# A change to a kernel

A Trainium2 kernel in raw Bass. Each change is traced through the code before it is run; then its result is given, and at the end why.

## The inputs

From the reference program:

~~~python
kernel_name = 'mk_decoder_preln_d4_seqx_r4_55d34e'
~~~

The reference program's inputs, by name, type and shape:

~~~text
x: float32 [8, 100, 256]
ctx_1024: float32 [8, 361, 256]
ctxb_2048x8: float32 [8, 361, 8]
mask_Bx1x1xS2_if1: int32 [8, 1, 1, 361]
mask_BxSxS2_bk0: bool [8, 100, 361]
L0_attn_w_q: float32 [16, 64, 256]
L0_attn_w_k: float32 [16, 64, 256]
L0_attn_w_v: float32 [16, 64, 256]
L0_attn_w_o: float32 [1024, 256]
L0_xattn_Wq: float32 [256, 256]
L0_xattn_bq: float32 [256]
L0_xattn_Wk: float32 [256, 256]
L0_xattn_bk: float32 [256]
L0_xattn_Wv: float32 [256, 256]
L0_xattn_bv: float32 [256]
L0_xattn_Wo: float32 [256, 256]
L0_xattn_bo: float32 [256]
L0_ffn_Ws1: float32 [256, 128]
L0_ffn_Ws2: float32 [128, 256]
L0_ffn_W1: float32 [8, 256, 128]
L0_ffn_W2: float32 [8, 128, 256]
L0_ffn_Wr: float32 [256, 8]
L1_attn_Wq: float32 [256, 256]
L1_attn_bq: float32 [256]
L1_attn_Wk: float32 [256, 256]
L1_attn_bk: float32 [256]
L1_attn_Wv: float32 [256, 256]
L1_attn_bv: float32 [256]
L1_attn_Wo: float32 [256, 256]
L1_attn_bo: float32 [256]
L1_xattn_Wq: float32 [256, 256]
L1_xattn_bq: float32 [256]
L1_xattn_Wk: float32 [256, 256]
L1_xattn_bk: float32 [256]
L1_xattn_Wv: float32 [256, 256]
L1_xattn_bv: float32 [256]
L1_xattn_Wo: float32 [256, 256]
L1_xattn_bo: float32 [256]
L1_ffn_gate_w: float32 [256, 8]
L1_ffn_gate_b: float32 [8]
L1_ffn_w1: float32 [8, 256, 1024]
L1_ffn_b1: float32 [8, 1024]
L1_ffn_w2: float32 [8, 1024, 256]
L1_ffn_b2: float32 [8, 256]
L1_ffn_ws1: float32 [256, 1024]
L1_ffn_bs1: float32 [1024]
L1_ffn_ws2: float32 [1024, 256]
L1_ffn_bs2: float32 [256]
L2_attn_delta: float32 [256, 2, 1]
L2_attn_alpha: float32 [256, 2, 1]
L2_attn_beta: float32 [256, 2, 1]
L2_attn_gamma: float32 [256, 2]
L2_attn_omega: float32 [256]
L2_xattn_Wq: float32 [256, 256]
L2_xattn_Wkv: float32 [512, 256]
L2_xattn_Wout: float32 [256, 256]
L2_ffn_Wr: float32 [8, 256]
L2_ffn_W1: float32 [8, 256, 1024]
L2_ffn_W2: float32 [8, 1024, 256]
L3_attn_q_c: float32 [64, 256]
L3_attn_beta: float32 [16]
L3_attn_Wq: float32 [256, 256]
L3_attn_bq: float32 [256]
L3_attn_Wk: float32 [256, 256]
L3_attn_bk: float32 [256]
L3_attn_Wv: float32 [256, 256]
L3_attn_bv: float32 [256]
L3_attn_Wo: float32 [256, 256]
L3_attn_bo: float32 [256]
L3_xattn_Wq: float32 [256, 256]
L3_xattn_Wk: float32 [256, 256]
L3_xattn_Wv: float32 [256, 256]
L3_xattn_Wo: float32 [256, 256]
L3_xattn_bo: float32 [256]
L3_ffn_Wg: float32 [256, 256]
L3_ffn_bg: float32 [256]
L3_ffn_We: float32 [8, 256, 256]
L3_ffn_be: float32 [8, 256]
~~~

## The kernel

This version passes the check below. Parts that the changes do not touch are left out, as marked.

~~~python
from contextlib import ExitStack
import numpy as np
import concourse.bass as bass
from concourse import mybir
B, S, E = 8, 100, 256
P = 128
KC = E // P
SKV = 361
CH = 121
NCH = 3
PADKV = CH * NCH
LAST = SKV - CH * (NCH - 1)
# ... lines 13 to 92 left out
class RowTiles:
    def __init__(self, net, ctx, name):
        self.kt = ctx.enter_context(net.nc.sbuf_tensor(name + "_kt", [P, 2, B, KC, PADKV], F32))
        self.q4 = ctx.enter_context(net.nc.sbuf_tensor(name + "_q4", [P, 2, B, KC, S], F32))
class Ahead:
    KEYS = [("k", b, m) for b in range(B) for m in range(KC)]
    V_PARTS = ((0, 2), (2, NCH))
    def __init__(self, net, ctx):
        self.net = net
        self.kt = ctx.enter_context(net.nc.sbuf_tensor("ahead_kt", [P, B, KC, SKV], F32))
# ... lines 103 to 111 left out
    def project(self, pe, what, u):
        kind, b, i = what
        bank, ctxt = self.bank(u), self.net.context.tile
        if kind == "k":
            for k in range(KC):
                last = pe.matmul(bank[:, 0:SKV], self.wk[:, k, i * P:(i + 1) * P], ctxt[:, b, k, :], start=k == 0, stop=k == KC - 1)
            return last
        for c in range(*self.V_PARTS[i]):
            at = (c - self.V_PARTS[i][0]) * E
            rows = self.rows_of(c)
            for k in range(KC):
                last = pe.matmul(bank[0:rows, at:at + E], ctxt[:, b, k, c * CH:c * CH + rows], self.wv[:, k, :], start=k == 0, stop=k == KC - 1)
        return last
# ... lines 125 to 136 left out
class Soon:
# ... lines 138 to 141 left out
    def __init__(self, net, ctx):
        def sb(name, shape):
            return ctx.enter_context(net.nc.sbuf_tensor("soon_" + name, shape, F32))
# ... lines 145 to 172 left out
def l0_attn(net):
    nc, dram = net.nc, net.dram
    H, D = 16, 64
    HD = H * D
    MC = HD // P
    PAIRS = B // 2
    OCTETS = 2 * B
    PS = 2 * S
    J = MC // 2
    HALF = HD // 2
    order = [("xt", 0, 0)]
    order += [(w, 0, i) for w in "qk" for i in (0, 1)]
    early, late = {}, {}
    for o in range(OCTETS):
# ... lines 187 to 203 left out
        order += first + second
    order.append(("out", B - 1, 1))
    unit = {what: u for u, what in enumerate(order)}
    RING = 3
    with ExitStack() as ctx:
        def sb(name, shape, dt=F32):
            return ctx.enter_context(nc.sbuf_tensor("l0a_" + name, shape, dt))
# ... lines 211 to 215 left out
        qt, kt = sb("qt", [P, 2, MC, PS]), sb("kt", [P, 2, MC, PS])
# ... lines 217 to 223 left out
        sem = {n: net.sem("l0a_" + n) for n in (
            "x0_loaded", "x1_loaded", "ident_loaded", "qk0_loaded", "qk1_loaded", "causal_loaded", "wv_loaded", "wo_loaded",
            "var_ready", "std_ready", "xn_ready", "unit_psum", "unit0_free", "unit1_free", "unit2_free",
            "s_psum", "s_taken", "s_ready", "e_ready", "p_ready", "pt_psum", "pt_ready", "y_psum", "y_ready")}
# ... lines 228 to 234 left out
        with nc.Block() as block:
# ... lines 236 to 249 left out
            def _(pe):
                def project(what):
                    kind, n, i = what
                    u = unit[what]
                    out = ring[u % RING]
                    if u >= RING:
                        pe.wait_ge(unit_free[u % RING], u // RING)
                    if kind == "xt":
                        if n == 0:
                            pe.wait_ge(sem["ident_loaded"], 16)
                        pe.wait_ge(sem["xn_ready"], n + 1)
                        for k in range(KC):
                            for a in range(2):
                                last = pe.transpose(out[:, (2 * k + a) * S:(2 * k + a + 1) * S], xn[:, n % 2, a, k * P:(k + 1) * P], net.ident[0:S, 0:S])
                    elif kind in "qk":
                        w = wq if kind == "q" else wk
                        if n == 0 and kind == "q" and i in (0, 2):
                            pe.wait_ge(sem["qk0_loaded" if i == 0 else "qk1_loaded"], 32)
                        if kind == "q" and i == 0:
                            wait_read(pe, ("xt", n, 0))
                        for j in range(2):
                            m = 2 * i + j
                            for k in range(KC):
                                last = pe.matmul(out[:, j * PS:(j + 1) * PS], w[:, k, m * P:(m + 1) * P], xt[:, n % 2, k, :],
                                                 start=k == 0, stop=k == KC - 1)
                    elif kind == "v":
                        if n == 0 and i == 0:
                            pe.wait_ge(sem["wv_loaded"], 16)
                        for k in range(KC):
                            last = pe.matmul(out[0:S, :], xt[:, n // 2 % 2, k, n % 2 * S:(n % 2 + 1) * S], wv[:, k, i * HALF:(i + 1) * HALF],
                                             start=k == 0, stop=k == KC - 1)
                    elif kind == "out":
                        if n == 0:
                            pe.wait_ge(sem["wo_loaded"], 16)
                        for m in range(i * J, MC):
                            if m % J == 0:
                                pe.wait_ge(sem["y_ready"], 2 * n + m // J + 1)
                            last = pe.matmul(out[0:S, 0:E], yt[:, n % 2, m, :], wo[:, m, :], start=m == 0, stop=m == MC - 1)
                    last.then_inc(sem["unit_psum"], 1)
                def score(o):
# ... lines 290 to 297 left out
                    for j in range(J):
                        for r in range(2):
                            last = pe.matmul(scored[:, r, j * S:(j + 1) * S], qt[r * D:(r + 1) * D, b // 2 % 2, p * J + j, cols],
# ... lines 301 to 325 left out
                for what in order[0:5]:
                    project(what)
                for o in range(OCTETS):
# ... lines 329 to 331 left out
                    for what in early[o]:
                        project(what)
                    if o >= 1:
                        weigh(o - 1)
                    for what in late[o]:
                        project(what)
# ... lines 338 to 344 left out
                project(order[-1])
            @block.scalar
            def _(act):
                def copy(what):
# ... lines 349 to 353 left out
                    elif kind in "qk":
                        dst, src = (qt if kind == "q" else kt)[:, n % 2, 2 * i:2 * i + 2, :].rearrange("p m s -> p (m s)"), src[:, 0:2 * PS]
# ... lines 356 to 369 left out
                for n, (b0, b1) in enumerate(((0, 2), (2, B))):
                    act.wait_ge(sem["var_ready"], n + 1)
                    act.activation(net.std[:, b0:b1], net.std[:, b0:b1], ACT.Sqrt).then_inc(sem["std_ready"], 1)
                    if n == 0:
                        for what in order[0:3]:
                            copy(what)
                act.preload_act_table(ACT.Exp)
                for what in order[3:5]:
# ... lines 378 to 396 left out
            def _(pool):
                pool.memset(net.tiles.q4[:], 0.0)
# ... lines 399 to 459 left out
def cross_attn16(net, name, rope=False, biases=False, key_mask=False, fresh=False, spread=False):
    nc, dram = net.nc, net.dram
    H, D, V, Q = 16, 16, 32, 4
    W = D + 1
    NQ = H // Q
    QUADS = B * NQ
    SCALE = D ** -0.5
    R = 32
# ... lines 468 to 470 left out
    HALF = B // 2
    COLS = HALF * S
    GROUPS = tuple((b, b + 2) for b in range(0, B, 2)) if spread else ((0, 2), (2, 4), (4, B))
    ctxt = None if fresh else net.context.tile
    kt, q4 = net.tiles.kt, net.tiles.q4
    with ExitStack() as ctx:
        def sb(n, shape, dt=F32):
            return ctx.enter_context(nc.sbuf_tensor(name + "_" + n, shape, dt))
        wk, wv, wq, wo = (None if fresh and n in ("wk", "wv") else sb(n, [P, KC, E]) for n in ("wk", "wv", "wq", "wo"))
        kd = None if spread else net.given.kd if fresh else sb("kd", [P, B, KC, PADKV])
        both = sb("both", [P, 2 * B * KC * S])
        xt = both[:, 0:B * KC * S].rearrange("p (k b s) -> p k b s", k=KC, b=B)
        qt = both[:, B * KC * S:2 * B * KC * S].rearrange("p (b k s) -> p b k s", k=KC, b=B)
        sums = both[:].rearrange("p (b g s) -> p b g s", b=B, g=NQ)
        if biases:
# ... lines 486 to 497 left out
        pt = sb("pt", [P, 3 * 2 * KC * COLS] if rope else [P, 2 * Q * NCH * S])
        if rope:
            with_cos, with_sin, moved = (pt[:, i * 2 * KC * COLS:(i + 1) * 2 * KC * COLS].rearrange("p (u m s) -> p u m s", u=2, m=KC) for i in range(3))
        pt = pt[0:CH, 0:2 * Q * NCH * S].rearrange("p (h c s) -> p h c s", h=2 * Q, c=NCH)
        q2 = sb("q2", [P, 2, S])
        v1 = net.soon.v1 if spread else net.given.v1 if fresh else sb("v1", [CH, B, NCH, H * W + V - W])
# ... lines 504 to 508 left out
        sem = {n: net.sem(name + "_" + n) for n in (
            "wk_loaded", "wv_loaded", "wq_loaded", "wo_loaded", "rope_loaded", "words_loaded", "row_loaded",
            "var_ready", "std_ready", "ones_ready", "q4_clear", "kt_clear", "mask_ready", "mask_stored", "valid_ready",
            "unit_psum", "unit0_free", "unit1_free", "unit2_free", "unit3_free", "xn_ready", "xt_ready", "some_ready", "moved", "rotated",
            "v_psum", "v_ready", "k_ready", "q_ready", "kt0_spread", "kt1_spread", "kt2_spread", "q0_spread", "q1_spread",
# ... lines 514 to 517 left out
        kt_spread = net.soon.kt_spread if spread else [sem[f"kt{i}_spread"] for i in range(len(GROUPS))]
        q_spread = [sem[f"q{i}_spread"] for i in range(2)]
        kt_pool = [sem[f"kt{i}_pool"] for i in range(3)]
        q_pool = [sem[f"q{i}_pool"] for i in range(2)]
        t_psum = (sem["t_even"], sem["t_odd"])
        v_free = sem["v_ready"]
        wide = net.wide
        scored = (net.turned[:, 0, :], net.turned[:, 1, :], net.summed[:, 0, :], net.summed[:, 1, :])
        v_bank = (net.turned, net.summed)
        SPREAD = 16 * (P // D) // (1 if fresh else 2)
        order = []
        for t in range(B):
            if not fresh:
# ... lines 531 to 538 stand in the diff
        UNITS = len(order)
        def freed(bank):
            return sum(u % 4 == bank for u in range(UNITS))
        def rows_of(c):
            return CH if c < NCH - 1 else LAST
        turns_of = []
        for t in range(B):
            turns_of.append(("k", t))
            if t in (2, 3):
                turns_of.append(("q", t - 2))
        place_of = {what: n for n, what in enumerate(turns_of)}
# ... lines 550 to 554 left out
        with nc.Block() as block:
            @block.sync
            def _(sp):
                if not fresh:
                    load_weights(sp, net, [(wk[:], dram[name + "_wk"])] + ([(bk[:], dram[name + "_bk"])] if biases else []), sem["wk_loaded"])
                if rope:
                    load_weights(sp, net, [(cos[:], dram["rope_cos"]), (sin[:], dram["rope_sin"])], sem["rope_loaded"])
                if not fresh:
                    load_weights(sp, net, [(wv[:], dram[name + "_wv"])] + ([(bv[:], dram[name + "_bv"] if rope else dram[name + "_bv"].partition_broadcast(P))] if biases else []),
# ... lines 564 to 566 left out
                load_weights(sp, net, [(wq[:], dram[name + "_wq"])] + ([(bq[:], dram[name + "_bq"])] if biases else []), sem["wq_loaded"])
                if not fresh:
                    load_weights(sp, net, [(q4[W::R], dram["mask_on" if key_mask else "mask_off"])], sem["row_loaded"])
                load_weights(sp, net, [(wo[:], dram[name + "_wo"])] + ([(bo[:], dram[name + "_bo"].partition_broadcast(S))] if bo is not None else []), sem["wo_loaded"])
                if key_mask:
                    sp.wait_ge(sem["mask_ready"], 1)
                    sp.dma_start(dram_mask, maskrow[:]).then_inc(sem["mask_stored"], 16)
                    sp.wait_ge(sem["mask_stored"], 16)
                    for jj in range(2):
                        sp.dma_start(kt[W::R, jj], dram_mask.partition_broadcast(Q)).then_inc(sem["mask_spread"], 16)
                def spread_queries(half):
# ... lines 578 to 584 stand in the diff
                    b0, b1 = GROUPS[group]
                    if fresh:
                        sp.wait_ge(sem["kt_clear"], b1 // 2)
                    else:
                        sp.wait_ge(sem["kt_clear"], 1)
                        sp.wait_ge(sem["k_ready"], KC * b1)
                    for j in range(0, P // D, 1 if fresh else 2):
                        to = R * (j % Q) + 1
                        sp.dma_start(kt[to:to + D, j // Q, b0:b1], kd[j * D:(j + 1) * D, b0:b1]).then_inc(kt_spread[group], 16)
                if not spread:
                    spread_keys(0)
                spread_queries(0)
                if not spread:
                    spread_keys(1)
                spread_queries(1)
                if not spread:
                    spread_keys(2)
            @block.tensor
            def _(pe):
                keep_busy(pe, net, 18 if fresh else 12)
                def project(what):
                    u = unit[what]
                    kind, b, m = what
                    bank = wide[:, u % 4, :]
                    if u >= 4:
                        pe.wait_ge(unit_free[u % 4], u // 4)
                    if kind == "k":
                        for k in range(KC):
                            last = pe.matmul(bank[:, 0:SKV], wk[:, k, m * P:(m + 1) * P], ctxt[:, b, k, :], start=k == 0, stop=k == KC - 1)
                    elif kind == "some":
                        pe.wait_ge(sem["valid_ready"], 1)
                        last = pe.matmul(bank[:, 0:B * NCH], ones[:], valid[:], start=True, stop=True)
                    elif kind == "x":
                        pe.wait_ge(sem["xn_ready"], 2 * b + 2)
                        for c in range(2):
                            for k in range(KC):
                                last = pe.transpose(bank[:, (2 * k + c) * S:(2 * k + c + 1) * S], xn[:, 2 * b + c, k * P:(k + 1) * P], net.ident[0:S, 0:S])
                    else:
                        pe.wait_ge(sem["xt_ready"], 2 * b + 2)
                        for k in range(KC):
                            last = pe.matmul(bank[:, 0:COLS], wq[:, k, m * P:(m + 1) * P],
                                             xt[:, k, b * HALF:(b + 1) * HALF, :].rearrange("p b s -> p (b s)"), start=k == 0, stop=k == KC - 1)
                    last.then_inc(sem["unit_psum"], 1)
# ... lines 628 to 630 left out
                    for c in range(NCH):
                        bank = v_bank[c // 2][0:rows_of(c), b % 2, (c % 2) * E:(c % 2 + 1) * E]
                        for k in range(KC):
                            last = pe.matmul(bank, ctxt[:, b, k, c * CH:c * CH + rows_of(c)], wv[:, k, :], start=k == 0, stop=k == KC - 1)
                    last.then_inc(sem["v_psum"], 1)
                def score(n, pair):
                    b, g = n // NQ, n % NQ
                    if pair == 0 and g == 0:
                        for group, (b0, _) in enumerate(GROUPS):
                            if b == b0:
                                pe.wait_ge(kt_spread[group], SPREAD)
# ... lines 642 to 650 stand in the diff
                        pe.matmul(wide[0:S, i, 0:SKV], q4[R * i:R * (i + 1), g % 2, b, g // 2, :], kt[R * i:R * (i + 1), g % 2, b, g // 2, 0:SKV],
                                  start=True, stop=True).then_inc(sem["s_psum"], 1)
                def turn_maxima(n):
                    pe.wait_ge(sem["m_ready"], 2 * n + 2)
                    pe.transpose(wide[:, 2, LOW:LOW + S], mx[:, n % 2, :], net.ident[0:S, 0:S]).then_inc(sem["mt_psum"], 1)
                def score_by_key(n, turns):
                    b, g = n // NQ, n % NQ
                    pe.wait_ge(sem["q2_ready"], n + 1)
                    if n >= 1:
                        pe.wait_ge(sem["p_ready"], Q * (n - 1) + turns[-1] + 1)
                    for c in range(NCH):
                        for j in turns:
                            i = TURN[j]
                            last = pe.matmul(scored[j][0:CH, c * S:(c + 1) * S], kt[R * i:R * (i + 1), g % 2, b, g // 2, c * CH:(c + 1) * CH],
                                             q2[R * i:R * (i + 1), n % 2, :], start=True, stop=True)
                            if c == NCH - 1:
                                last.then_inc(t_psum[j % 2], 1)
                def weigh(n):
                    b, g = n // NQ, n % NQ
                    pe.wait_ge(sem["p_ready"], min(Q * (n + 1) + 1, Q * QUADS))
                    if n >= 1:
                        pe.wait_ge(sem["sums_ready"], n)
                    for c in range(NCH):
                        for j in range(Q):
                            i = TURN[j]
                            last = pe.matmul(scored[0][i * V:(i + 1) * V, LOW:LOW + S], v1[0:rows_of(c), b, c, (Q * g + i) * W:(Q * g + i) * W + V],
                                             pt[0:rows_of(c), (Q * n + j) % 8, c, :], start=c == 0, stop=c == NCH - 1)
# ... lines 678 to 701 left out
                def project_context():
                    pe.wait_ge(sem["wk_loaded"], 32 if biases else 16)
                    for t in range(B):
                        net.context.wait(pe, t)
                        for m in range(KC):
                            project(("k", t, m))
                        if t == 1:
                            pe.wait_ge(sem["wv_loaded"], 32 if biases else 16)
                            values(0)
                        if t == 1:
                            values(1)
                            if key_mask:
                                project(("some", 0, 0))
                            for a in range(HALF):
                                project(("x", a, 0))
                        if 2 <= t < B - 1:
                            values(t)
                        if t in (2, 3):
                            if t == 2:
                                pe.wait_ge(sem["wq_loaded"], 32 if biases else 16)
# ... lines 722 to 731 stand in the diff
                    project_context()
                for bank in range(4):
                    pe.wait_ge(unit_free[bank], freed(bank))
                if key_mask:
                    pe.wait_ge(sem["mask_spread"], 32)
                if not fresh:
                    pe.wait_ge(sem["row_loaded"], 16)
                score(0, 0)
                score(0, 1)
                if not fresh:
                    values(B - 1)
                score(1, 0)
                if not fresh:
# ... lines 745 to 767 left out
            def _(act):
# ... lines 769 to 772 left out
                def keys(b, m):
                    u = unit["k", b, m]
                    act.wait_ge(sem["unit_psum"], u + 1)
                    if biases:
# ... lines 777 to 791 left out
                for t in range(B):
                    if rope and t == 1:
                        values(0)
                    if not rope and not fresh:
                        for m in range(KC):
                            keys(t, m)
                    if t == 1:
                        if rope:
                            values(1)
                        for a in range(HALF):
# ... lines 802 to 807 stand in the diff
                        act.wait_ge(t_psum[j % 2], h // 2 + 1)
                        if n >= 2:
                            act.wait_ge(sem["w_psum"], n - 1)
                        act.activation(pt[:, h % 8], scored[j][0:CH, 0:NCH * S].rearrange("s (c t) -> s c t", c=NCH), ACT.Exp).then_inc(sem["p_ready"], 1)
                def copy_yt(b):
                    act.wait_ge(sem["yt_psum"], b + 1)
                    if b >= 2:
                        act.wait_ge(sem["out_psum"], b - 1)
                    if rope:
                        for k in range(KC):
# ... lines 818 to 837 left out
            def _(pool):
# ... lines 839 to 843 left out
                if not spread:
                    if fresh:
# ... lines 846 to 850 left out
                if fresh:
# ... lines 852 to 854 left out
                if fresh:
                    pool.wait_ge(sem["xn_ready"], B)
                    pool.memset(q4[:], 0.0)
                    pool.drain().then_inc(sem["q4_clear"], 1)
                if fresh and not spread:
# ... lines 860 to 862 left out
                def rotated(kind, b):
# ... lines 864 to 873 left out
                    for m in range(KC):
                        last = pool.tensor_tensor(qt[:, b * HALF:(b + 1) * HALF, m, :], with_cos[:, n % 2, m].rearrange("p (b s) -> p b s", b=HALF),
                                                  some[:, b * HALF:(b + 1) * HALF].unsqueeze(2).broadcast_to([P, HALF, S]), ALU.mult)
                    last.then_inc(sem["rotated"], 1)
                    pool.drain().then_inc(sem["q_ready"], KC)
                def spread_queries(half):
                    pool.wait_ge(sem["q_ready"], KC * (half + 1))
                    for j in range(1, P // D, 2):
                        to = R * (j % Q) + 1
                        pool.dma_start(q4[to:to + D, j // Q, half * HALF:(half + 1) * HALF], qt[j * D:(j + 1) * D, half * HALF:(half + 1) * HALF]).then_inc(q_pool[half], 16)
                def spread_keys(group):
                    b0, b1 = GROUPS[group]
                    pool.wait_ge(sem["k_ready"], KC * b1)
                    for j in range(1, P // D, 2):
                        to = R * (j % Q) + 1
                        pool.dma_start(kt[to:to + D, j // Q, b0:b1], kd[j * D:(j + 1) * D, b0:b1]).then_inc(kt_pool[group], 16)
                if rope:
                    for what in turns_of:
# ... lines 892 to 896 left out
                        if what[0] == "q":
                            spread_queries(what[1])
                    spread_keys(2)
                elif not fresh:
                    spread_keys(0)
                    spread_queries(0)
                    spread_keys(1)
                    spread_queries(1)
                    spread_keys(2)
            @block.vector
            def _(dve):
# ... lines 908 to 948 left out
                if biases:
                    dve.wait_ge(sem["wq_loaded"], 32)
# ... lines 951 to 956 left out
                def queries(half, m):
# ... lines 958 to 960 left out
                    dst = qt[:, half * HALF:(half + 1) * HALF, m, :]
                    if biases:
# ... lines 963 to 965 left out
                    dve.drain().then_inc(sem["q_ready"], 1)
                for t in range(B):
                    if rope and t >= 1:
                        rotate("k", t)
                    if not rope and not fresh and t == 1:
                        values(0)
                        values(1)
                    if not rope and not fresh and 2 <= t < B - 1:
# ... lines 974 to 986 left out
                def highest(n, pair):
                    dve.wait_ge(sem["s_psum"], Q * n + 2 * pair + 2)
                    dve.tensor_reduce(mx[:, n % 2, :].rearrange("s (i r) -> s i r", r=R)[:, 2 * pair:2 * pair + 2, 0:1],
                                      wide[0:S, 2 * pair:2 * pair + 2, 0:SKV], X_AX, ALU.max).then_inc(sem["m_ready"], 1)
                def with_maxima(n):
                    b, g = n // NQ, n % NQ
                    dve.wait_ge(sem["mt_psum"], n + 1)
                    if n + 1 < QUADS:
                        dve.wait_ge(sem["s_psum"], Q * (n + 2))
# ... lines 996 to 998 left out
                    dve.tensor_tensor(q2[:, n % 2, :], q4[:, g % 2, b, g // 2, :], wide[:, 2, LOW:LOW + S], ALU.add).then_inc(sem["q2_ready"], 1)
# ... lines 1000 to 1019 left out
                if not rope and not fresh:
# ... lines 1021 to 1039 left out
def l2_cross(net):
    nc, dram = net.nc, net.dram
    D = 64
    SCALE = D ** -0.5
    HALF = B // 2
# ... lines 1045 to 1047 left out
    order = [("x", a, 0) for a in range(HALF)] + [("q", half, m) for half in range(2) for m in range(KC)]
    unit = {what: u for u, what in enumerate(order)}
# ... lines 1050 to 1052 left out
    with ExitStack() as ctx:
        def sb(n, shape, dt=F32):
            return ctx.enter_context(nc.sbuf_tensor("l2x_" + n, shape, dt))
# ... lines 1056 to 1059 left out
        xt, qt = sb("xt", [P, KC, B, S]), sb("qt", [P, KC, B, S])
# ... lines 1061 to 1066 left out
        sem = {n: net.sem("l2x_" + n) for n in (
            "wq_loaded", "wo_loaded", "words_loaded", "var_ready", "std_ready", "cleared", "xn_ready",
# ... lines 1069 to 1081 left out
        with nc.Block() as block:
            @block.sync
            def _(sp):
                sp.dma_start(wq[:], dram["l2x_wq"]).then_inc(sem["wq_loaded"], 16)
# ... lines 1086 to 1088 left out
            def _(pe):
                keep_busy(pe, net, 12)
                def project(what):
                    kind, b, i = what
                    u = unit[what]
                    out = ring[u % RING]
                    if u >= RING:
                        pe.wait_ge(unit_free[u % RING], u // RING)
                    if kind == "x":
                        pe.wait_ge(sem["xn_ready"], 2 * b + 2)
                        for c in range(2):
                            for k in range(KC):
                                last = pe.transpose(out[:, (2 * k + c) * S:(2 * k + c + 1) * S], xn[:, 2 * b + c, k * P:(k + 1) * P], net.ident[0:S, 0:S])
                    else:
                        wait_read(pe, ("x", 2 * b + 1, 0))
                        for k in range(KC):
                            last = pe.matmul(out[:, 0:COLS], wq[:, k, i * P:(i + 1) * P],
                                             xt[:, k, b * HALF:(b + 1) * HALF, :].rearrange("p b s -> p (b s)"), start=k == 0, stop=k == KC - 1)
                    last.then_inc(sem["unit_psum"], 1)
                def score(u):
# ... lines 1109 to 1113 left out
                    for r in range(2):
                        last = pe.matmul(scored(u, r), qt[r * D:(r + 1) * D, m, b, :], kt[r * D:(r + 1) * D, b, m, :], start=True, stop=True)
# ... lines 1116 to 1141 left out
                for a in range(HALF):
                    project(("x", a, 0))
                pe.wait_ge(sem["wq_loaded"], 16)
                for what in order[HALF:]:
                    project(what)
                score(0)
                for what in order[HALF:]:
# ... lines 1149 to 1161 left out
            def _(act):
# ... lines 1163 to 1169 left out
                def copy_q(half, m):
                    u = unit["q", half, m]
                    act.wait_ge(sem["unit_psum"], u + 1)
                    act.activation(qt[:, m, half * HALF:(half + 1) * HALF, :].rearrange("p b s -> p (b s)"),
# ... lines 1174 to 1208 left out
            def _(dve):
# ... lines 1210 to 1212 left out
                def copy_q(half, m):
                    u = unit["q", half, m]
                    dve.wait_ge(sem["unit_psum"], u + 1)
                    dve.tensor_copy(qt[:, m, half * HALF:(half + 1) * HALF, :].rearrange("p b s -> p (b s)"),
# ... lines 1217 to 1285 left out
def l0_ffn(net):
# ... lines 1287 to 1290 left out
    HALF = B * S // 2
    HALF_B = B // 2
    with ExitStack() as ctx:
        def sb(n, shape, dt=F32):
            return ctx.enter_context(nc.sbuf_tensor("l0f_" + n, shape, dt))
# ... lines 1296 to 1308 left out
        sem = {n: net.sem("l0f_" + n) for n in (
            "loaded", "w0", "w1", "w2", "var_ready", "std_ready", "xn_ready", "xt_psum", "xt_ready", "l_psum",
            "l_taken", "gap_ready", "exp_ready", "h_psum", "h_ready", "y_psum", "y_added")}
# ... lines 1312 to 1417 left out
def l1_attn(net):
    nc, dram = net.nc, net.dram
    H, D, V, Q, R = 16, 16, 32, 4, 32
    W = D + 1
    NQ = H // Q
    HALF = B // 2
# ... lines 1424 to 1429 left out
    with ExitStack() as ctx:
        def sb(n, shape, dt=F32):
            return ctx.enter_context(nc.sbuf_tensor("l1a_" + n, shape, dt))
# ... lines 1433 to 1440 left out
        scratch = sb("scratch", [P, 2 * Q * NQ * S])
        xt = scratch[:, 0:KC * B * S].rearrange("p (k b s) -> p k b s", k=KC, b=B)
        sq = scratch[0:S, KC * B * S:KC * B * S + SQ * 2 * E].rearrange("s (n e) -> s n e", n=SQ)
        num, den = (scratch[0:S, i * Q * NQ * S:(i + 1) * Q * NQ * S].rearrange("s (i j t) -> s i j t", i=Q, j=NQ) for i in range(2))
# ... lines 1445 to 1451 left out
        wt = net.tiles.q4[0:S].rearrange("s r b k t -> s (r b k t)").rearrange("s (n i j t) -> s n i j t", n=2, i=Q, j=NQ)
# ... lines 1453 to 1456 left out
        sem = {n: net.sem("l1a_" + n) for n in (
            "loaded", "var_ready", "std_ready", "xn_ready", "xt_psum", "xt_ready", "qkv_psum", "qkv_ready", "sq_ready", "sum_ready",
            "root_ready", "qk_ready", "qkt_psum", "qkt_ready", "qm_ready", "cos_psum", "cos_read", "den_ready", "wt_ready", "w_psum", "sums_ready",
            "back_psum", "y_ready", "yt_psum", "yt_ready", "out_psum", "out_done", "cleared", "padded", "x_ready",
            "k_psum", "k_taken", "k_ready", "v_psum", "v_taken", "gate_sum", "gate_exp", "gate_ready")}
# ... lines 1462 to 1468 left out
        with nc.Block() as block:
            @block.sync
            def _(sp):
                load_weights(sp, net, pairs, sem["loaded"])
                sp.wait_ge(sem["padded"], 1)
                for n in range(GROUPS):
                    sp.wait_ge(sem["k_ready"], 2 * KC * (n + 1))
                    slot = 2 * (n % 2)
                    for j in range(KT):
                        to = R * (j % Q) + 1
                        sp.dma_start(net.tiles.kt[to:to + D, j // Q, 2 * n:2 * n + 2], soon.kd[j * D:(j + 1) * D, slot:slot + 2]).then_inc(soon.kt_spread[n], 16)
            @block.tensor
            def _(pe):
# ... lines 1482 to 1531 left out
                def cosines(b, pair):
# ... lines 1533 to 1536 left out
                    for g in range(NQ):
                        for i in (2 * pair, 2 * pair + 1):
                            last = pe.matmul(wide[0:S, i, g * S:(g + 1) * S], qkt[R * i:R * (i + 1), b % 2, KC + g // 2, :],
                                             qm[R * i:R * (i + 1), b % 2, g // 2, g % 2, :], start=True, stop=True)
                            if g == NQ - 1:
                                last.then_inc(sem["cos_psum"], 1)
                def weigh(b):
# ... lines 1544 to 1547 left out
                    for g in range(NQ):
                        for j in range(Q):
                            i, place = bank_and_place(Q * g + j)
                            last = pe.matmul(turned[j * V:(j + 1) * V, 0, g * S:(g + 1) * S], v1[:, b, (Q * g + j) * W:(Q * g + j) * W + V], wt[:, b % 2, i, place, :],
# ... lines 1552 to 1568 left out
                def project(b):
                    pe.wait_ge(sem["yt_ready"], b + 1)
                    for k in range(KC):
                        last = pe.matmul(summed[0:S, 1, E:2 * E], yt[:, b % 2, k, :], wo[:, k, :], start=k == 0, stop=k == KC - 1)
                    last.then_inc(sem["out_psum"], 1)
# ... lines 1574 to 1589 left out
                for n in range(B + 3):
# ... lines 1591 to 1595 left out
                    if n >= 3:
                        project(n - 3)
# ... lines 1598 to 1610 left out
            def _(act):
# ... lines 1612 to 1629 left out
                def copy_qkt(b):
                    act.wait_ge(sem["qkt_psum"], b + 1)
                    if b >= 2:
                        act.wait_ge(sem["cos_psum"], Q * (b - 1))
                    act.activation(qkt[:, b % 2], turned[:, 0, 0:2 * KC * S].rearrange("p (k s) -> p k s", k=2 * KC), ACT.Copy).then_inc(sem["qkt_ready"], 1)
                def scores(b, pair):
                    banks = slice(2 * pair, 2 * pair + 2)
                    got = wide[0:S, banks, 0:NQ * S]
                    act.wait_ge(sem["cos_psum"], Q * b + 2 * pair + 2)
# ... lines 1639 to 1683 left out
            def _(pool):
                def mask(b):
                    pool.wait_ge(sem["qkt_ready"], b + 1)
                    if b >= 2:
                        pool.wait_ge(sem["cos_psum"], Q * (b - 1))
# ... lines 1689 to 1818 left out
def l1_ffn(net):
# ... lines 1820 to 1836 left out
    with ExitStack() as ctx:
        def sb(n, shape, dt=F32):
            return ctx.enter_context(nc.sbuf_tensor("l1f_" + n, shape, dt))
# ... lines 1840 to 1842 left out
        before, ones = sb("before", [S, S]), sb("ones", [S, P])
# ... lines 1844 to 1872 left out
        sem = {n: net.sem("l1f_" + n) for n in (
            "loaded", "shared_loaded", "w0", "w1", "w2", "r0", "r1", "r2", "zeros_ready", "cleared", "var_ready", "std_ready", "xn_ready",
            "xt_psum", "xt_ready", "l_psum", "gap_ready", "exp_ready", "both_ready", "count_psum", "tiles_ready", "place_ready",
            "scattered", "sh_psum", "sh_ready", "sy_psum", "sy_added", "rt_psum", "rt_ready", "h_psum", "h_ready",
            "y_psum", "y_ready", "stored0", "stored1", "wk_loaded", "wv_loaded", "unit_psum", "unit0_free", "unit1_free", "unit2_free", "unit3_free")}
# ... lines 1878 to 1890 left out
        with nc.Block() as block:
# ... lines 1892 to 1931 left out
            def _(pe):
# ... lines 1933 to 2000 left out
                def project(u):
                    if u >= 4:
                        pe.wait_ge(unit_free[u % 4], u // 4)
                    ahead.project(pe, units[u], u).then_inc(sem["unit_psum"], 1)
                pe.wait_ge(sem["wk_loaded"], 16)
                for u in range(KEYS):
                    project(u)
# ... lines 2008 to 2017 left out
                for u in range(KEYS, len(units)):
                    project(u)
# ... lines 2020 to 2155 left out
def l2_attn(net):
# ... lines 2157 to 2160 left out
    with ExitStack() as ctx:
        def sb(n, shape, dt=F32):
            return ctx.enter_context(nc.sbuf_tensor("l2a_" + n, shape, dt))
# ... lines 2164 to 2176 left out
        sem = {n: net.sem("l2a_" + n) for n in (
            "loaded", "var_ready", "std_ready", "xn_ready", "xt_psum", "xt_ready", "gates_ready", "z_ready", "silu_ready", "zt_psum", "zt_added",
            "unit_psum", "unit0_free", "unit1_free", "unit2_free", "unit3_free")}
        unit_free = [sem[f"unit{i}_free"] for i in range(4)]
        turned, summed = net.turned, net.summed
        with nc.Block() as block:
# ... lines 2183 to 2186 left out
            def _(pe):
                keep_busy(pe, net, 18)
                def project(u):
                    if u >= 4:
                        pe.wait_ge(unit_free[u % 4], u // 4)
                    ahead.project(pe, units[u], u).then_inc(sem["unit_psum"], 1)
                for u in range(4):
                    project(u)
# ... lines 2195 to 2201 left out
                for u in range(4, len(units)):
                    project(u)
# ... lines 2204 to 2267 left out
def l2_ffn(net):
# ... lines 2269 to 2280 left out
    H, D = 16, 16
    W = D + 1
    order = [("k", b, m) for b in range(B) for m in range(KC)] + [("v", b, i) for b in range(B) for i in range(2)]
    unit = {what: u for u, what in enumerate(order)}
# ... lines 2285 to 2287 left out
    with ExitStack() as ctx:
        def sb(n, shape, dt=F32):
            return ctx.enter_context(nc.sbuf_tensor("l2f_" + n, shape, dt))
# ... lines 2291 to 2294 left out
        before, ones = sb("before", [S, S]), sb("ones", [S, S])
# ... lines 2296 to 2315 left out
        sem = {n: net.sem("l2f_" + n) for n in (
            "loaded", "wk_loaded", "wv_loaded", "w0", "w1", "w2", "w3", "r0", "r1", "r2", "r3", "var_ready", "std_ready", "xn_ready",
            "xt_psum", "xt_ready", "l_psum", "gap_ready", "exp_ready", "both_ready", "count_psum", "place_ready", "scattered", "padded",
            "unit_psum", "unit0_free", "unit1_free", "unit2_free", "unit3_free", "rt_psum", "rt_ready", "h_psum", "h_ready",
            "y_psum", "yt_ready", "o_psum", "y_ready", "stored0", "stored1")}
# ... lines 2321 to 2325 left out
        with nc.Block() as block:
# ... lines 2327 to 2369 left out
            def _(pe):
                keep_busy(pe, net, 18)
                def project(what):
                    kind, b, i = what
                    u = unit[what]
                    bank = wide[:, u % RING, :]
                    if u >= RING:
                        pe.wait_ge(unit_free[u % RING], u // RING)
                    if kind == "k":
                        if i == 0:
                            net.context.wait(pe, b)
                        for k in range(KC):
                            last = pe.matmul(bank[:, 0:SKV], wk[:, k, i * P:(i + 1) * P], net.context.tile[:, b, k, :], start=k == 0, stop=k == KC - 1)
                    else:
                        for c in range(*V_PARTS[i]):
                            at = (c - V_PARTS[i][0]) * E
                            for k in range(KC):
                                last = pe.matmul(bank[0:rows_of(c), at:at + E], net.context.tile[:, b, k, c * CH:c * CH + rows_of(c)], wv[:, k, :],
                                                 start=k == 0, stop=k == KC - 1)
                    last.then_inc(sem["unit_psum"], 1)
# ... lines 2390 to 2407 left out
                for what in order[0:COUNTED]:
                    project(what)
# ... lines 2410 to 2414 left out
                for what in order[COUNTED:2 * (B + AHEAD)]:
                    project(what)
# ... lines 2417 to 2442 left out
                for what in order[2 * (B + AHEAD) - RING:2 * (B + AHEAD)]:
# ... lines 2444 to 2458 left out
                rest = order[2 * (B + AHEAD):]
                project(rest[0])
                turn_out(NE - 1)
                for what in rest[1:]:
                    project(what)
            @block.scalar
            def _(act):
# ... lines 2466 to 2488 left out
                for what in order[0:2 * (B + AHEAD)]:
# ... lines 2490 to 2499 left out
                for what in order[2 * (B + AHEAD):]:
# ... lines 2501 to 2571 left out
def l3_attn(net):
    nc, dram = net.nc, net.dram
    H, D, C, T = 16, 16, 64, B
    R, G = 32, 4
    HC = H * C
    TOKENS = S * T
# ... lines 2578 to 2585 left out
    order = [("x", a, 0) for a in range(T // 2)] + [("k", 0, 0), ("k", 0, 1)] + [("a", 0, j) for j in range(4)]
    order += [("k", 1, 0), ("k", 1, 1)] + [("a", 0, j) for j in range(4, 8)] + [("q", 0, 0), ("q", 0, 1)]
    order += [("a", 1, j) for j in range(4)] + [("q", 1, 0), ("q", 1, 1), ("v", 0, 0), ("v", 1, 0)] + [("a", 1, j) for j in range(4, 8)]
    order += [("c", n, i) for n in range(3) for i in range(2)] + [("v", n, 0) for n in range(2, NB)]
    order += [("c", n, i) for n in range(3, NB) for i in range(2)]
    unit = {what: u for u, what in enumerate(order)}
    shifts = {what: i for i, what in enumerate(what for what in order if what[0] == "a")}
    with ExitStack() as ctx:
        def sb(n, shape, dt=F32):
            return ctx.enter_context(nc.sbuf_tensor("l3a_" + n, shape, dt))
# ... lines 2596 to 2609 left out
        kt, qt = sb("kt", [P, KC, TOKENS]), sb("qt", [P, KC, 2, TOKENS])
# ... lines 2611 to 2613 left out
        v = sb("v", [P, NB, H // 2, 2 * R])
# ... lines 2615 to 2618 left out
        sem = {n: net.sem("l3a_" + n) for n in (
            "wk_loaded", "qc_loaded", "beta_loaded", "wq_loaded", "wv_loaded", "mask_loaded", "bo_loaded", "wo_loaded",
# ... lines 2621 to 2640 left out
        with nc.Block() as block:
            @block.sync
            def _(sp):
# ... lines 2644 to 2646 left out
                load_weights(sp, net, [(wq, dram["l3a_wq"])], sem["wq_loaded"])
# ... lines 2648 to 2652 left out
            def _(pe):
                keep_busy(pe, net, 18)
                def project(what):
                    kind, n, i = what
                    u = unit[what]
                    out = ring[u % RING]
                    if u >= RING:
                        pe.wait_ge(unit_free[u % RING], u // RING)
                    if kind == "x":
                        pe.wait_ge(sem["xn_ready"], 2 * n + 2)
                        for k in range(KC):
                            for c in range(2):
                                last = pe.transpose(out[:, (2 * k + c) * S:(2 * k + c + 1) * S], xn[:, 2 * n + c, k * P:(k + 1) * P], net.ident[0:S, 0:S])
                    elif kind in "kq":
                        w = wk if kind == "k" else wq
                        t0, t1 = HALVES[n]
                        for k in range(KC):
                            last = pe.matmul(out[:, 0:t1 - t0], w[:, k, i * P:(i + 1) * P], xt[:, k, t0:t1], start=k == 0, stop=k == KC - 1)
                    elif kind == "a":
                        wait_read(pe, ("k", n, i // G))
                        rows = slice(R * (i % G), R * (i % G + 1))
                        t0, t1 = HALVES[n]
                        last = pe.matmul(out[:, 0:t1 - t0], qc[rows, i // G, :], kt[rows, i // G, t0:t1], start=True, stop=True)
                    elif kind == "v":
                        for k in range(KC):
                            last = pe.matmul(out[0:rows_of(n), 0:E], xt[:, k, tokens_of(n)], wv[:, k, :], start=k == 0, stop=k == KC - 1)
                    elif kind == "c":
                        for j in range(4 * i, 4 * i + 4):
                            pe.wait_ge(sem["cw_ready"], shifts["a", int(n >= 3), j] + 1)
                            last = pe.transpose(out[0:rows_of(n), j % 4 * P:(j % 4 + 1) * P], cwt[:, j, tokens_of(n)], net.ident[:])
                    last.then_inc(sem["unit_psum"], 1)
                def score(n):
                    rows = rows_of(n)
                    for g in range(KC):
                        for i in range(G):
                            if g == 0 and n >= 3:
                                pe.wait_ge(sem["share_ready"], G * (n - 3) + i + 1)
                            last = pe.matmul(wide[0:rows, i, g * 2 * P:(g + 1) * 2 * P].rearrange("p (r t) -> p r t", r=2)[:, :, 0:rows],
                                             kt[R * i:R * (i + 1), g, tokens_of(n)], qt[R * i:R * (i + 1), g, :, tokens_of(n)], start=True, stop=True)
# ... lines 2692 to 2730 left out
                def weigh(n):
# ... lines 2732 to 2735 left out
                    for g in range(KC):
                        for r in range(2):
                            for i in range(G):
                                last = pe.matmul(summed[R * i:R * (i + 1), 0, g * P:g * P + rows], v[0:rows, n, G * g + i, r * R:(r + 1) * R],
                                                 share[0:rows, 2 * g + r, i, 0:rows], start=r == 0, stop=r == 1)
                    last.then_inc(sem["o_psum"], 1)
                for n in range(T // 2):
                    project(("x", n, 0))
# ... lines 2744 to 2746 left out
                project(("k", 0, 0))
                project(("k", 0, 1))
                pe.wait_ge(sem["qc_loaded"], 16)
                for what in order[6:16]:
                    project(what)
                pe.wait_ge(sem["wq_loaded"], 16)
                for what in order[16:24]:
                    project(what)
                pe.wait_ge(sem["wv_loaded"], 32)
                for what in order[24:]:
                    project(what)
                for what in order[-RING:]:
# ... lines 2759 to 2789 left out
            def _(act):
# ... lines 2791 to 2794 left out
                def copy(what):
# ... lines 2796 to 2802 left out
                    elif kind == "q":
                        t0, t1 = HALVES[n]
                        for r in range(2):
                            last = act.activation(qt[:, i, r, t0:t1], src[:, 0:t1 - t0], ACT.Identity, bias=bq[:, r, i:i + 1], scale=qs[:, r, i:i + 1])
# ... lines 2807 to 2988 left out
def l3_ffn(net):
    nc, dram = net.nc, net.dram
    BANKS = NE * E // 512
    with ExitStack() as ctx:
        def sb(n, shape, dt=F32):
            return ctx.enter_context(nc.sbuf_tensor("l3f_" + n, shape, dt))
# ... lines 2995 to 3009 left out
        sem = {n: net.sem("l3f_" + n) for n in (
            "loaded", "var_ready", "std_ready", "xn_ready", "xt_psum", "xt_ready", "g_psum", "lg_ready", "top_ready", "ex_ready",
            "hot_ready", "ht_psum", "ht_ready", "b_psum", "b_read", "z_psum", "z_read")}
# ... lines 3013 to 3117 left out
def more_layouts(a, d, wide, col):
# ... lines 3119 to 3146 left out
    H, D, C = 16, 16, 64
# ... lines 3148 to 3164 left out
def build(nc, dram):
    with ExitStack() as ctx:
# ... lines 3167 to 3179 left out
        cross_attn16(net, "l3x", fresh=True)
        l3_ffn(net)
        store(net)
def front(net):
    l0_attn(net)
    cross_attn16(net, "l0x", rope=True, biases=True, key_mask=True)
    with ExitStack() as ctx:
# ... lines 3187 to 3189 left out
        cross_attn16(net, "l1x", biases=True, fresh=True, spread=True)
# ... lines 3191 to 3204 left out
    for D in (16, 64):
# ... lines 3206 to 3231 left out
    D = 16
# ... lines 3233 to 3251 left out
~~~

## The check

Each version is built for the chip and then run in the instruction-level simulator with its race detector on. The run must end, and the outputs must be finite and agree with the reference within bounds. A version can fail by a data race, a semaphore race, a deadlock, NaN or inf, wrong values, a read of memory that it has not written, or a refusal by the build. The simulator fills memory that was never written with NaN and refuses most reads of bytes that still belong to an earlier tile.

## Change 1, to the kernel above

~~~diff
--- before.py
+++ after.py
@@ -531,8 +531,10 @@
                 order += [("k", t, m) for m in range(KC)]
             if key_mask and t == 1:
                 order.append(("some", 0, 0))
-            if t == 1:
+            if t == 1 and not fresh:
                 order += [("x", a, 0) for a in range(HALF)]
+            if t in (2, 3) and fresh:
+                order += [("x", a, 0) for a in ((0, 1) if t == 2 else (2, 3))]
             if t in (2, 3):
                 order += [("q", t - 2, m) for m in range(KC)]
         unit = {what: u for u, what in enumerate(order)}
@@ -578,7 +580,7 @@
                     if fresh and half == 0:
                         sp.wait_ge(sem["q4_clear"], 1)
                     sp.wait_ge(sem["q_ready"], KC * (half + 1))
-                    for j in range(0, P // D, 1 if fresh else 2):
+                    for j in range(0, P // D, 2):
                         to = R * (j % Q) + 1
                         sp.dma_start(q4[to:to + D, j // Q, half * HALF:(half + 1) * HALF], qt[j * D:(j + 1) * D, half * HALF:(half + 1) * HALF]).then_inc(q_spread[half], 16)
                 def spread_keys(group):
@@ -642,9 +644,8 @@
                                 if not fresh:
                                     pe.wait_ge(kt_pool[group], SPREAD)
                     if pair == 0 and g == 0 and b % HALF == 0:
-                        pe.wait_ge(q_spread[b // HALF], SPREAD)
-                        if not fresh:
-                            pe.wait_ge(q_pool[b // HALF], SPREAD)
+                        pe.wait_ge(q_spread[b // HALF], 16 * (P // D) // 2)
+                        pe.wait_ge(q_pool[b // HALF], 16 * (P // D) // 2)
                     if n >= 1:
                         pe.wait_ge(sem["m_ready"], 2 * (n - 1) + pair + 1)
                     for i in (2 * pair, 2 * pair + 1):
@@ -722,10 +723,11 @@
                             for m in range(KC):
                                 project(("q", t - 2, m))
                 if fresh:
-                    for a in range(HALF):
-                        project(("x", a, 0))
-                    pe.wait_ge(sem["wq_loaded"], 32 if biases else 16)
                     for half in range(2):
+                        for a in (2 * half, 2 * half + 1):
+                            project(("x", a, 0))
+                        if half == 0:
+                            pe.wait_ge(sem["wq_loaded"], 32 if biases else 16)
                         for m in range(KC):
                             project(("q", half, m))
                 else:
@@ -802,6 +804,16 @@
                             turned_x(a)
                     if rope and 2 <= t < B - 1:
                         values(t)
+                def spread_queries(half):
+                    if half == 0:
+                        act.wait_ge(sem["q4_clear"], 1)
+                    act.wait_ge(sem["q_ready"], KC * (half + 1))
+                    for j in range(1, P // D, 2):
+                        to = R * (j % Q) + 1
+                        act.dma_start(q4[to:to + D, j // Q, half * HALF:(half + 1) * HALF], qt[j * D:(j + 1) * D, half * HALF:(half + 1) * HALF]).then_inc(q_pool[half], 16)
+                if fresh:
+                    for half in range(2):
+                        spread_queries(half)
                 def exps(n, turns):
                     for j in turns:
                         h = Q * n + j
~~~

### Trace

1. The hunks in order.
 - H1: in fresh mode the unit order becomes x0, x1, q00, q01, x2, x3, q10, q11. This sets unit indices and `wide` banks u % 4.
 - H2: SP `spread_queries` steps j by 2 (q4, qt, `q_spread`).
 - H3: `score` waits for 64 on both `q_spread` and `q_pool`.
 - H4: PE issues the x and q units interleaved; the `wq_loaded` wait moves after x1.
 - H5: ACT gets `spread_queries`, DMAs for odd j from qt into q4, incrementing `q_pool`, run for fresh only, after its copy loop.

2. H1 against H4: does PE's issue order match the unit numbers? For fresh, t = 0 and 1 add nothing. t = 2 adds ("x",0),("x",1),("q",0,0),("q",0,1), units 0 to 3. t = 3 adds x2, x3, q10, q11, units 4 to 7. PE runs half 0: a in (0, 1), then q m = 0, 1; half 1: a in (2, 3), then q. The sequences are equal, so `unit_psum` counts each unit at u + 1. The "some" entry needs `key_mask`, which neither fresh call sets. Only l1x and l3x are fresh; l0x keeps x at t == 1, before its q units.

3. Bank turns. x0 has bank 0, x1 bank 1, q00 bank 2, q01 bank 3, x2 bank 0, x3 bank 1, q10 bank 2, q11 bank 3. Unit 4 waits `unit_free[0]` >= 1, which only x0's reader can give, since x0 is that bank's sole earlier unit. Units 6 and 7 wait on the readers of q00 and q01. The later `pe.wait_ge(unit_free[bank], freed(bank))` asks for 2 in every bank, as two units use each. The copies' increments lie in omitted lines, but their lookups are by name (`unit["k", b, m]` shows the style), and the diff does not alter them.

4. Could the interleave deadlock? PE at q00 waits `xt_ready` >= 2*0 + 2 = 2. ACT's printed loop does `turned_x(a)` for a = 0..3 at t == 1, so the first two copies give 2 with only x0 and x1 issued. ACT then blocks in `turned_x(2)` until x2, unit 4. PE reaches x2 after q00 and q01, whose banks 2 and 3 are first uses, and x2 needs bank 0 freed by `turned_x(0)`. q10 needs `xt_ready` >= 4, from x2 and x3, and bank 2 freed by the reader of q00, which has its input. No cycle appears, provided queries are taken half 0 first; that omitted order was already the unit order.

5. xt overlap: q00 reads xt for batches 0:4, ACT writes batches 4:8 for a = 2, 3 (each x unit carries two). The column ranges per k are disjoint. q10 reads 4:8 only after `xt_ready` reaches 4.

6. The moved `wq_loaded` wait: the first matmul reading wq is q00, and the wait sits inside `if half == 0` directly before that m loop. In half 1 PE has already passed it. The transposes of x0 and x1 read xn and ident, not wq.

7. Counts for H2, H3 and H5. P // D = 8. SP j = 0, 2, 4, 6 gives 4 × 16 = 64 on `q_spread[half]`; ACT j = 1, 3, 5, 7 gives 64 on `q_pool[half]`. The waits are `16 * (P // D) // 2` = 64. For l0x SP already used step 2 and Pool gives 64 for odd j; SPREAD there was 128 // 2 = 64, so it is unchanged. Fresh SPREAD stays 128 for keys, matching a step of 1 in l3x. For `q_pool` the full sum of the four DMAs is awaited, so the Trainium skill's warning that DMAs sharing one semaphore can fill a partial count does not bite.

8. Do names exist in fresh mode, and can another engine also raise `q_pool`? `q_pool = [sem[f"q{i}_pool"] for i in range(2)]` is built unconditionally. Pool's `spread_queries` runs only under `if rope:` or `elif not fresh:`. Thus ACT is the sole incrementer in fresh calls. Each call prefixes names with l1x or l3x.

9. Is ACT's DMA legal and ordered? The Trainium skill's DMA page says ACT issues HWDGE DMAs; this is a plain fp32 SBUF-to-SBUF copy. Destination partitions are R*(j % 4) + 1, 16 of them: j = 1 gives 33:49, j = 7 gives 97:113. Source j*16: 16:32 up to 112:128. Both stay in bounds. SP's even j hit starts 1 and 65 and ACT's odd j hit 33 and 97, disjoint even with j // Q.

10. q4's zeroing: Pool's `pool.memset(q4[:], 0.0)` then `pool.drain().then_inc(sem["q4_clear"], 1)`. ACT waits `q4_clear` >= 1 before its first DMA; half 1 is issued later on the same sequencer, so it is covered. qt's content: DVE's `dve.drain().then_inc(sem["q_ready"], 1)` per (half, m) gives 2 then 4, and ACT waits KC*(half+1) = 2, then 4.

11. ACT's neighbours: before the new block all four `turned_x` are done; after it come the exps. ACT holds until `q_ready` = 4, which needs q11. PE issues q11 before `score(0, 0)`, and the DVE queries need no exps. `q4_clear` needs `xn_ready` >= B and Pool's earlier work, some of it omitted; SP already depended on that. PE's score(0) then needs only completed DMAs. No loop through ACT forms.

12. Readers of q4 after the split. PE waits both semaphores at b = 0 (n = 0) and b = 4 (n = 16) for pair 0. DVE reads q4 in `with_maxima` after `mt_psum` >= n + 1, raised by PE after those waits, so odd-j rows are covered too.

13. Reuse of `both`: sums of b 0..3 cover columns 0:1600, the xt half; the last xt reader, q11, precedes all scores on PE, and its bank is freed first. Sums of b >= 4 cover 1600:3200, qt. Could ACT's half-1 DMA still be reading qt? The first such sums follow weigh(16), hence score(16), where PE waited `q_pool[1]` and `q_spread[1]` at 64. This closes.

14. Weighing: no printed line leaves a fault. The riskiest new access is ACT's DMA of odd j into q4; `act.wait_ge(sem["q4_clear"], 1)` and `pe.wait_ge(q_pool[b // HALF], 16 * (P // D) // 2)` close it on both sides. What remains is the omitted DVE and ACT copies, which would have to depend on the old unit numbers to break. The forecast is a pass.

Verdict before the run: it passes the check (chance of passing: 88 in 100).

### Result

The version passed the check.

## Why change 1 passed

A near version deadlocked:

~~~text
DeadlockException: Deadlock detected!
simulate(): machine quiescent with 40 timeline(s) still parked — deadlock:
  core 0 I-6153: parked on SemWait { wait: SyncWait { sync_type: semaphore, id: 147, ant_name: Some("l1x_q0_pool"), wait_mode: sem_ge_imm, wait_value: Some(64), wait_reg: None }, receive_overhead_ns: 29 }
  core 0 I-7495: parked on SemWait { wait: SyncWait { sync_type: semaphore, id: 154, ant_name: Some("l1x_t_even"), wait_mode: sem_ge_imm, wait_value: Some(1), wait_reg: None }, receive_overhead_ns: 8 }
[cut]
~~~

From that version to this one:

~~~diff
--- before.py
+++ after.py
@@ -812,5 +812,5 @@
                         to = R * (j % Q) + 1
                         act.dma_start(q4[to:to + D, j // Q, half * HALF:(half + 1) * HALF], qt[j * D:(j + 1) * D, half * HALF:(half + 1) * HALF]).then_inc(q_pool[half], 16)
-                if fresh and not spread:
+                if fresh:
                     for half in range(2):
                         spread_queries(half)
~~~

The easiest place to break is the count on `q_pool`. `score` now waits unconditionally in every call: `pe.wait_ge(q_pool[b // HALF], 16 * (P // D) // 2)`, which is 16 * 8 // 2 = 64. Pool's `spread_queries` is reached only under `if rope:` or `elif not fresh:`, so in a fresh call the only source is ACT's new block: j = 1, 3, 5, 7, four DMAs of 16, 64 in all. SP's step of 2 supplies the other 64 on `q_spread`.

The guard `if fresh:` makes that source cover both fresh calls: l3x, with `spread` at its default of False, and l1x, called with `fresh=True, spread=True`.

The near version has `if fresh and not spread:`, which skips ACT's DMAs in l1x. Its message fits: I-6153 is parked on `l1x_q0_pool` for 64, likely PE in `score(0, 0)`. I-7495, on `l1x_t_even` for 1, is likely ACT's first exps, which need PE's later key scores. The message prints no engines, and its list is cut.

The deciding rule comes from the code: a wait needs its increments on every flag combination that reaches it. A chip run of the near version was not run.

The trace in hindsight. The forecast was right. Steps 7 and 8 decided it: 4 × 16 = 64 on each semaphore, with ACT the sole incrementer of `q_pool` in both fresh calls. 

Step 8 did not set the guard against l1x's `spread=True`, the combination on which the near version hung. Steps 3, 4, 10, 11 and 13 lean on left-out lines for the copies, the `xt_ready` increments and the writes of sums. The result settles, for the simulator, the doubt in step 14 that those copies might depend on the old unit numbers.

To carry over. When part of a DMA spread moves to another engine and the consumer's wait becomes unconditional, evaluate the new producer's guard for every call's flags and recount the increments under each.
